# A change to a kernel

A Trainium2 kernel in raw Bass. Each change is traced through the code before it is run; then its result is given, and at the end why.

## The inputs

From the reference program:

~~~python
kernel_name = 'mk_gnn_preln_d2_gnn_r8_310ea3'
~~~

The reference program's inputs, by name, type and shape:

~~~text
x: float32 [6250, 64]
src: int32 [206250]
dst: int32 [206250]
L0_gnn_W1: float32 [64, 128]
L0_gnn_b1: float32 [128]
L0_gnn_W2: float32 [128, 128]
L0_gnn_b2: float32 [128]
L0_gnn_W3: float32 [128, 128]
L0_gnn_b3: float32 [128]
L0_gnn_W4: float32 [128, 64]
L0_gnn_b4: float32 [64]
L1_gnn_WM1: float32 [64, 128]
L1_gnn_bM1: float32 [128]
L1_gnn_WM2: float32 [128, 128]
L1_gnn_bM2: float32 [128]
L1_gnn_WM3: float32 [128, 64]
L1_gnn_bM3: float32 [64]
L1_gnn_WU1: float32 [128, 128]
L1_gnn_bU1: float32 [128]
L1_gnn_WU2: float32 [128, 128]
L1_gnn_bU2: float32 [128]
L1_gnn_WU3: float32 [128, 64]
L1_gnn_bU3: float32 [64]
~~~

## The kernel

This version passes the check below. Parts that the changes do not touch are left out, as marked.

~~~python
import numpy as np
import concourse.bass as bass
from concourse import mybir
from contextlib import ExitStack
FP32 = mybir.dt.float32
BF16 = mybir.dt.bfloat16
I32 = mybir.dt.int32
ALU = mybir.AluOpType
ACT = mybir.ActivationFunctionType
AX = mybir.AxisListType
P = 128
N = 6250
E = 206250
# ... lines 14 to 16 left out
NWP = -(-NW // 4) * 4
NB4 = NWP // 4
NT = -(-E // (P * P))
NCH = -(-E // P)
J = -(-(E // NW) // P) + 3
COLS = NT * P + 40
# ... lines 23 to 35 left out
SKIP = NT * P
# ... lines 37 to 46 left out
    def sem(self, name):
        self.sems.append(self.ctx.enter_context(self.nc.semaphore(f"{self.tag}_{name}")))
        return self.sems[-1]
# ... lines 50 to 55 left out
                def _(pool):
                    for s in self.sems:
                        pool.sem_clear(s)
        return self.ctx.__exit__(*error)
def group_pairs(eng, row):
    return eng.value_load(row[0:1, 2 * NW:2 * NW + 1], min_val=NW // 2 - 2, max_val=GMAX // 2 - 2) + 2
def sort_edges(nc, tag, src, dst, dram, row, left, load_rest):
    with ExitStack() as ctx:
        def sb(name, shape, dt):
            return ctx.enter_context(nc.sbuf_tensor(name, shape, dt))
        key = sb("key", [P, COLS], FP32)
        tile_of = sb("tile_of", [P, COLS], BF16)
        low = sb("low", [P, 2, COLS], BF16)
# ... lines 69 to 84 left out
        with Phase(nc, "columns") as ph:
            tmp = ph.sb
            srow = tmp("srow", [P, NT, P], I32)
            drow = tmp("drow", [P, NT, P], I32)
            bits = tmp("bits", [P, NT, P], I32)
            hi = tmp("hi", [P, NT, P], I32)
            rows = [tmp(n, [P, NT, P], FP32) for n in ("key_row", "tile_row", "slow_row", "dlow_row")]
            dhi = tmp("dhi", [P, NT, P], FP32)
            dmax = tmp("dmax", [P, NT], FP32)
            dmin = tmp("dmin", [P, NT], FP32)
            cid1 = tmp("cid1", [P, NT], FP32)
            wgrid = tmp("wgrid", [P, NW, NT], FP32)
            hit = tmp("hit", [P, 2, NW, NT], FP32)
            ends = tmp("ends", [P, 2, NW], FP32)
            span = tmp("span", [NW, 4], FP32)
            span_i = tmp("span_i", [NW, 2], I32)
            steps = tmp("steps", [NW, NCH // J + 1], FP32)
            stepped = tmp("stepped", [NW, NCH // J + 1], FP32)
            onesf = tmp("onesf", [NW, P], FP32)
            pairs_i = tmp("pairs_i", [1, 2], I32)
            pairs_f = tmp("pairs_f", [1, 1], FP32)
            pt = [ph.ps(f"pt{i}", [P, 4, P]) for i in range(4)]
            pe_ends = ph.ps("pe_ends", [NW, 2, P])
            pe_tot = ph.ps("pe_tot", [P, 1])
            loaded = ph.sem("edges_loaded")
            padded = ph.sem("padding_set")
# ... lines 111 to 117 stand in the diff
            table_out = ph.sem("table_written")
            table_in = ph.sem("table_read")
            table_done = ph.sem("table_ready")
            full = E // P
            in_last = full - (NT - 1) * P
            rest = E - full * P
            with nc.Block() as block:
                @block.sync
                def _(sp):
                    sp.wait_ge(padded, 2)
                    for edges, to in ((dst, drow), (src, srow)):
                        sp.dma_start(to[:, 0:NT - 1, :],
                                     edges[0:(NT - 1) * P * P].rearrange("(t c e) -> c t e", c=P, e=P)
                                     ).then_inc(loaded, 16)
                        sp.dma_start(to[0:in_last, NT - 1, :],
                                     edges[(NT - 1) * P * P:full * P].rearrange("(c e) -> c e", e=P)
                                     ).then_inc(loaded, 16)
                        if rest:
                            sp.dma_start(to[in_last:in_last + 1, NT - 1, 0:rest],
                                         edges[full * P:E].rearrange("(c e) -> c e", c=1)
                                         ).then_inc(loaded, 16)
                    load_rest(sp)
                    sp.wait_ge(table_done, 1)
                    sp.dma_start(dram["window"][:].rearrange("(w k) -> w k", k=2),
                                 span_i[:, :]).then_inc(table_out, 16)
                    sp.wait_ge(table_out, 16)
                    sp.dma_start(row[:, 0:2 * NW], dram["window"][:].rearrange("(o k) -> o k", o=1)
                                 ).then_inc(table_in, 16)
                    sp.wait_ge(table_in, 16)
                @block.gpsimd
                def _(pool):
                    nc.gpsimd.memset(drow[:, NT - 1, :], FAR).then_inc(padded, 1)
                    nc.gpsimd.memset(srow[:, NT - 1, :], 0).then_inc(padded, 1)
                    kw = dict(allow_small_or_imprecise_dtypes=True)
                    nc.gpsimd.iota(free[:, :], [[1, P]], 0, 0, **kw).then_inc(consts, 1)
                    nc.gpsimd.iota(part[:, :], [[0, 1]], 0, 1, **kw).then_inc(consts, 1)
                    nc.gpsimd.iota(window_no[:, :], [[1, NW]], 0, 0, **kw).then_inc(consts, 1)
                    nc.gpsimd.iota(minus64w[:, :], [[-64, NW]], 0, 0, **kw).then_inc(consts, 1)
                    nc.gpsimd.iota(cid1[:, :], [[P, NT]], 1, 1, **kw).then_inc(consts, 1)
                    nc.gpsimd.iota(wgrid[:, :, :], [[1, NW], [0, NT]], 0, 0, **kw).then_inc(consts, 1)
                    nc.gpsimd.iota(steps[:, :], [[J, NCH // J + 1]], 0, 0, **kw).then_inc(consts, 1)
                    nc.gpsimd.memset(ones[:, :], 1.0)
                    nc.gpsimd.memset(onesf[:, :], 1.0)
                    nc.gpsimd.memset(key[:, NT * P:COLS], float(FAR))
                    nc.gpsimd.memset(tile_of[:, NT * P:COLS], 0.0)
                    nc.gpsimd.memset(low[:, :, NT * P:COLS], 0.0).then_inc(consts, 1)
                    nc.gpsimd.iota(grid_a[:, :, :], [[1, NW], [0, J]], 0, 0, **kw)
                    nc.gpsimd.iota(tile_rb[:, :], [[RB, NW]], 0, 0, **kw)
                    nc.gpsimd.iota(lane_x[:, 0:1], [[0, 1]], -NW, 1, **kw)
                    nc.gpsimd.iota(grid_k[:, :, :], [[1, P], [0, J]], 0, 0, **kw)
                    nc.gpsimd.iota(grid_x[:, :, :], [[1, MAIN_X], [0, J]], 1, 0, **kw)
                    nc.gpsimd.iota(grid_r[:, :], [[1, SLOTS - MAIN]], MAIN_X + 1, 0, **kw).then_inc(grids, 1)
                @block.vector
                def _(dve):
# ... lines 172 to 178 left out
                    v.tensor_scalar(ident[:, :], free[:, :], part[:, 0:1], None, ALU.is_equal)
                    link(v.tensor_scalar(tri[:, :], free[:, :], part[:, 0:1], None, ALU.is_gt))
                    key_row, tile_row, slow_row, dlow_row = rows
                    dve.wait_ge(loaded, 96 if rest else 64)
                    link(v.tensor_scalar(hi[:, :, :], drow[:, :, :], 7, 6, ALU.logical_shift_right, ALU.logical_shift_left))
                    v.tensor_scalar(key_row[:, :, :], hi[:, :, :], 1.0, None, ALU.mult)
                    link(v.tensor_scalar(bits[:, :, :], srow[:, :, :], 7, None, ALU.logical_shift_right))
                    link(v.tensor_copy(tile_row[:, :, :], bits[:, :, :]))
                    link(v.tensor_scalar(dhi[:, :, :], hi[:, :, :], 1.0 / 64, None, ALU.mult))
                    link(v.tensor_tensor(key_row[:, :, :], key_row[:, :, :], tile_row[:, :, :], ALU.add))
                    link(v.tensor_scalar(bits[:, :, :], srow[:, :, :], 127, None, ALU.bitwise_and))
                    link(v.tensor_scalar(slow_row[:, :, :], bits[:, :, :], 1.0, None, ALU.add))
                    link(v.tensor_scalar(hi[:, :, :], drow[:, :, :], 127, None, ALU.bitwise_and))
                    link(v.tensor_scalar(dlow_row[:, :, :], hi[:, :, :], 1.0, None, ALU.add))
                    rows_done = done[0]
                    assert rows_done == ROWS_DONE
                    v.tensor_reduce(dmax[:, :], dhi[:, :, :], AX.X, ALU.max)
                    link(v.tensor_reduce(dmin[:, :], dhi[:, :, :], AX.X, ALU.min))
                    wide = [P, NW, NT]
                    v.tensor_tensor(hit[:, 0, :, :], dmax[:, None, :].broadcast_to(wide), wgrid[:, :, :], ALU.is_ge)
                    link(v.tensor_tensor(hit[:, 1, :, :], dmin[:, None, :].broadcast_to(wide), wgrid[:, :, :], ALU.is_le))
                    link(v.tensor_scalar(dmax[:, :], cid1[:, :], float(-1 - NT * P), None, ALU.add))
                    v.tensor_tensor(hit[:, 0, :, :], hit[:, 0, :, :], dmax[:, None, :].broadcast_to(wide), ALU.mult)
                    link(v.tensor_tensor(hit[:, 1, :, :], hit[:, 1, :, :], cid1[:, None, :].broadcast_to(wide), ALU.mult))
# ... lines 203 to 215 stand in the diff
                    link(v.tensor_scalar(span[:, 0:1], span[:, 0:1], float(NT * P), None, ALU.add))
                    link(v.tensor_tensor(span[:, 2:3], span[:, 1:2], span[:, 0:1], ALU.subtract))
                    link(v.tensor_scalar(stepped[:, :], steps[:, :], span[:, 2:3], None, ALU.is_lt))
                    link(v.tensor_reduce(span[:, 3:4], stepped[:, :], AX.X, ALU.add))
                    link(v.tensor_scalar(span[:, 3:4], span[:, 3:4], 1.0, None, ALU.max))
                    v.tensor_copy(span_i[:, 0:1], span[:, 0:1])
                    v.tensor_copy(span_i[:, 1:2], span[:, 3:4]).then_inc(table_done, 1)
                    v.engine_nop().then_inc(counted, 1)
                    dve.wait_ge(summed, 1)
                    link(v.tensor_scalar(pairs_i[:, 0:1], pe_tot[0:1, :], -3.0, None, ALU.add))
                    link(v.tensor_scalar(pairs_i[:, 1:2], pairs_i[:, 0:1], 1, None, ALU.logical_shift_right))
                    link(v.tensor_copy(pairs_f[:, 0:1], pairs_i[:, 1:2]))
# ... lines 228 to 239 stand in the diff
                    pe.wait_ge(step, ENDS_DONE)
                    for k in range(2):
                        nc.tensor.transpose(pe_ends[:, k, :], ends[:, k, :], ident[:, :]).then_inc(ends_turned, 1)
                    pe.wait_ge(counted, 1)
                    nc.tensor.matmul(pe_tot[:, :], onesf[:, :], span[:, 3:4], start=True, stop=True).then_inc(summed, 1)
        ph = sort_phase
        sb = ph.sb
        def pair(name, shape, dt):
            return [ph.sb(f"{name}{i}", shape, dt) for i in range(2)]
        stage_key = sb("stage_key", [P, 2, J], BF16)
        stage_tile = sb("stage_tile", [P, 2, J], BF16)
        stage_low = sb("stage_low", [P, 2, 2, J], BF16)
        stage_win = sb("stage_win", [P, 2, 1], FP32)
        bucket = sb("bucket", [P, 2, NW, J], BF16)
        bucket_kept = sb("bucket_kept", [P, 2, NW, J], BF16)
        place = pair("place", [P, P, J], BF16)
        cargo = pair("cargo", [P, 2, SLOTS, J], BF16)
        extra = pair("extra", [P, MAIN_X, J], BF16)
        low_main = pair("low_main", [P, 2, J], BF16)
        low_f = sb("low_f", [P, 2, J])
        resets = sb("resets", [P, NW, J])
        ranks = sb("ranks", [P, NW, J])
        picked = sb("picked", [P, NW, J])
        rank = sb("rank", [P, J])
# ... lines 264 to 284 left out
        sem = ph.sem
# ... lines 286 to 326 left out
        with nc.Block() as block:
            @block.scalar
            def _(act):
                registers = {n: act.alloc_register(f"act_{n}") for n in ("number", "column", "column_before", "window_before")}
                def value(name, least, most):
                    return act.snap(registers[name], min_val=least, max_val=most)
                def stage_key_of(col, w):
                    m = value("number", 1, GMAX)
                    act.wait_ge(bucketed, m)
                    nc.scalar.activation(stage_key[:, bass.ds((m + 1) & 1, 1), :].rearrange("p o j -> p (o j)"),
                                         key[:, bass.ds(col, J)], ACT.Identity,
                                         bias=minus64w[:, bass.ds(w, 1)]).then_inc(key_staged, 1)
                def stage_rest(m, col, w):
# ... lines 340 to 344 left out
                    nc.scalar.activation(of(stage_tile), tile_of[:, bass.ds(col, J)], ACT.Identity)
                    nc.scalar.activation(of(stage_win), window_no[:, bass.ds(w, 1)], ACT.Identity)
                    nc.scalar.activation(stage_low[:, bass.ds(b, 1), :, :].rearrange("p o k j -> p (o k) j"), low[:, :, bass.ds(col, J)],
                                         ACT.Identity).then_inc(staged, 1)
                    act.wait_ge(bucketed, m + 2)
                    act.wait_ge(cargoed, m)
                    nc.scalar.activation(bucket_kept[:, bass.ds(b, 1), :, :].rearrange("p o a j -> p (o a j)"),
                                         bucket[:, bass.ds(b, 1), :, :].rearrange("p o a j -> p (o a j)"),
                                         ACT.Identity).then_inc(bucket_copied, 1)
# ... lines 354 to 358 left out
                with act.Fori(0, NW) as w:
                    act.reg_mov(registers["column"], act.value_load(row[0:1, bass.ds(w * 2, 1)], min_val=0, max_val=NT * P))
                    n = act.value_load(row[0:1, bass.ds(w * 2 + 1, 1)], min_val=1, max_val=NCH // J + 1)
                    with act.Fori(0, n):
                        stage_key_of(value("column", 0, SKIP), w)
                        with act.If(value("number", 1, GMAX) > 1):
# ... lines 365 to 369 left out
                lone = act.snap((value("number", 1, GMAX) + 1) & 1, min_val=0, max_val=1)
                with act.If(lone > 0):
                    stage_key_of(SKIP, NW - 1)
                stage_before()
                with act.If(lone > 0):
                    stage_rest(value("number", 1, GMAX), SKIP, NW - 1)
            @block.gpsimd
            def _(pool):
# ... lines 378 to 390 left out
                def cargo_of(g, b, before, behind):
                    pool.wait_ge(rare_ready, g + 1)
                    pool.sem_inc(passed, 1)
                    rare = pool.value_load(meta[b][0:1, 1:2], min_val=0, max_val=RARE_BLOCKS)
# ... lines 395 to 398 left out
                    with pool.If(pool.snap(dirty[b], min_val=0, max_val=1) > 0):
                        nc.gpsimd.memset(cargo[b][:, :, MAIN:SLOTS, :], 0.0).then_inc(zeroed, 1)
                        pool.reg_mov(dirty[b], 0)
                    with pool.If(rare > 0):
                        done = pool.snap(copies, min_val=1, max_val=1 << 20)
# ... lines 404 to 416 left out
                    if behind:
# ... lines 418 to 427 left out
            def _(dve):
# ... lines 429 to 543 left out
                def group(g, b, before, behind):
# ... lines 545 to 550 left out
                    if behind:
# ... lines 552 to 555 left out
                    if behind == 2:
                        to_bucket(g + 2, b)
                    rows_and_slots(g, b, behind == 2)
# ... lines 559 to 568 left out
                v.tensor_tensor(left[:, :], left_f[:, 0:1], left_f[:, 1:2], ALU.max)
            @block.tensor
            def _(pe):
                def base(g, b):
                    pe.wait_ge(bucketed, g + 3)
                    if not (isinstance(g, int) and g < 2):
                        pe.wait_ge(resets_set, g - 1)
                    for j in range(J):
                        nc.tensor.matmul(ps_base[b][:, :], tri[:, :], bucket[:, b, :, j],
                                         start=(j == 0), stop=(j == J - 1))
                    for j in range(J):
                        last = nc.tensor.matmul(ps_cnt[b][:, :], ones[:, :], bucket[:, b, :, j],
                                                start=(j == 0), stop=(j == J - 1))
                    last.then_inc(based, 1)
                def permute(g, b):
                    pe.wait_ge(placed, g + 1)
                    pe.wait_ge(cargoed, g + 3)
                    pe.wait_ge(stage_free_pool, g + 3)
                    pe.wait_ge(sorted_out, g + 1)
                    for j in range(J):
                        last = nc.tensor.matmul(ps_sorted[b][:, :, :], place[b][:, :, j], cargo[b][:, :, :, j],
                                                start=(j == 0), stop=(j == J - 1))
                    last.then_inc(permuted, 1)
                def group(g, b, before, behind):
                    pe.wait_ge(picked_ready, g + 1)
                    pe.wait_ge(picked_by_pool, g + 1)
                    for i in range(NW // 7):
# ... lines 596 to 605 stand in the diff
                n = over_groups(pe, group)
                permute(n * 2 - 1, 1)
            @block.sync
            def _(sp):
                def store_columns(g, b):
                    sp.wait_ge(sorted_out, g + 3)
                    sp.dma_start(dram["main"][bass.ds(g, 1), :, :].rearrange("o p (k s) -> (o p) k s", k=2),
                                 sorted_sb[b][:, :, 0:MAIN]).then_inc(stored[b], 16)
                    sp.dma_start(dram["rare"][bass.ds(g, 1), :, :].rearrange("o p (k s) -> (o p) k s", k=2),
                                 sorted_sb[b][:, :, MAIN:SLOTS]).then_inc(rare_stored[b], 16)
                def store(g, b, before, behind):
                    sp.wait_ge(meta_ready, g + 1)
                    sp.dma_start(dram["meta"][bass.ds(g, 1), :, :].rearrange("o p k -> (o p) k"),
                                 meta[b][:, :]).then_inc(meta_stored[b], 16)
                    if before == 2:
                        store_columns(g - 2, b)
                for b in range(2):
                    sp.sem_inc(stored[b], 16)
                    sp.sem_inc(rare_stored[b], 16)
                n = over_groups(sp, store)
                for b in range(2):
                    store_columns(n * 2 - 2 + b, b)
                for b in range(2):
                    sp.wait_ge(stored[b], n * 16 + 16)
                    sp.wait_ge(rare_stored[b], n * 16 + 16)
                    sp.wait_ge(meta_stored[b], n * 16)
                sp.sem_inc(passed, 1)
def known_pairs(eng, row):
    return eng.value_load(row[0:1, 2 * NW + 1:2 * NW + 2], min_val=NW // 2 - 2, max_val=KEPT // 2 - 2) + 2
# ... lines 635 to 642 left out
def aggregate(nc, tag, dram, row, parts, width, acc, build):
    with Phase(nc, tag) as ph:
# ... lines 645 to 661 left out
        if build:
            grid4 = ph.sb("grid4", [P, P, 4], BF16)
# ... lines 664 to 666 left out
            grid_ready = ph.sem("grid_ready")
# ... lines 668 to 689 left out
        with nc.Block() as block:
            @block.sync
            def _(sp):
# ... lines 693 to 700 left out
                def load_counts(g, b):
                    for p in range(PIECES):
                        cs = slice(p * PIECE * 4, min(MAIN, (p + 1) * PIECE * 4))
# ... lines 704 to 716 left out
            def _(pool):
                if build:
                    nc.gpsimd.iota(grid4[:, :, :], [[1, P], [0, 4]], 1, 0,
                                   allow_small_or_imprecise_dtypes=True).then_inc(grid_ready, 1)
                def fetch_tiles(g, b):
                    pool.wait_ge(meta_in[b], (g - b) * 8 + 16)
                    pool.sem_inc(meta_seen, 1)
                    a = [pool.value_load(metas[b][0:1, NW + x, 0:1], min_val=0, max_val=NW - 1) for x in range(MAIN_X)]
                    if not at_start(g, 2):
                        pool.wait_ge(group_out, g - 1)
                    for x in range(MAIN_X):
                        last = nc.gpsimd.tensor_copy(
                            xtiles[b][:, x, :].bitcast(I32),
                            parts[:, bass.ds(a[x], 1), :, :].rearrange("p o t f -> p (o t f)").bitcast(I32))
                    last.then_inc(tiles_ready, 1)
                over_pairs(pool, row, fetch_tiles)
            @block.vector
            def _(dve):
                v = nc.vector
                wreg = dve.alloc_register(f"{tag}_window")
                def load_window(g, b):
                    dve.wait_ge(meta_in[b], (g - b) * 8 + 16)
                    dve.sem_inc(meta_seen, 1)
                    dve.reg_mov(wreg, dve.value_load(metas[b][0:1, 0, 2:3], min_val=0, max_val=NW - 1))
                def add_group(g, b):
                    w = dve.snap(wreg, min_val=0, max_val=NW - 1)
# ... lines 743 to 748 left out
                def one_hots(g, b):
                    dve.wait_ge(list_in[b], (g - b) * 8 + 16)
                    for k in range(B):
# ... lines 752 to 755 left out
                        v.tensor_tensor(hot[slot(k)][:, :, :, 0:len(c)], grid4[:, None, :, 0:len(c)].broadcast_to(shape),
# ... lines 757 to 765 left out
                if build:
                    dve.wait_ge(grid_ready, 1)
# ... lines 768 to 811 left out
            if build:
                @block.scalar
                def _(act):
                    def copy_counts(g, b):
                        if not at_start(g, 2):
                            act.wait_ge(group_out, g - 1)
                            act.wait_ge(kept[b], (g - b) * 8)
                        for k in range(B):
                            act.wait_ge(cnt_ready, g * B + k + 1)
                            c = columns(k)
                            nc.scalar.activation(cnts[b][:, c.start:c.stop, :], ps_cnts[slot(k)][:, 0:len(c), :],
                                                 ACT.Identity).then_inc(cnt_copied, 1)
                        act.wait_ge(cnt_copied, g * B + B)
                        act.dma_start(dram["counts"][bass.ds(g, 1), :, :].rearrange("o p k -> (o p) k"),
                                      cnts[b][:, :, :].rearrange("p c d -> p (c d)")).then_inc(kept[b], 16)
                    n = over_pairs(act, row, copy_counts)
                    for b in range(2):
                        act.wait_ge(kept[b], n * 16)
                    act.sem_inc(meta_seen, 1)
def aggregate_rest(nc, tag, dram, row, left, parts, width, acc):
    with Phase(nc, tag) as ph:
        meta = ph.sb("meta", [1, P, 4], I32)
        grid4 = ph.sb("grid4", [P, P, 4], BF16)
# ... lines 835 to 840 left out
        grid_ready = ph.sem("grid_ready")
# ... lines 842 to 851 left out
        def over_rest(eng, name, of_group, of_block):
            def registers(what):
                r = eng.alloc_register(f"{tag}_{name}_{what}")
                eng.reg_mov(r, 1)
                return r, lambda: eng.snap(r, min_val=1, max_val=1 << 24)
            (block_r, block_no), (group_r, group_no) = registers("blocks"), registers("groups")
            any_left = eng.value_load(left[0:1, 0:1], min_val=0, max_val=1)
            def groups(lo, hi, first_column, main_blocks):
                with eng.Fori(lo, hi) as g:
                    if name == "sp":
                        for s in seen.values():
                            eng.wait_ge(s, g + 1)
                        eng.dma_start(meta[:, :, :].rearrange("o p k -> o (p k)"),
                                      dram["meta"][bass.ds(g, 1), :, :].rearrange("o p k -> o (p k)")).then_inc(meta_in, 16)
                    eng.wait_ge(meta_in, g * 16 + 16)
                    eng.sem_inc(passed, 1)
                    blocks = eng.value_load(meta[0:1, 0, 1:2], min_val=0, max_val=RARE_BLOCKS) + main_blocks
                    with eng.If(blocks > 0):
                        of_group(g, group_no(), block_no())
                        eng.reg_add(group_r, group_r, 1)
                        with eng.Fori(0, blocks) as t:
                            of_block(t * 4 + first_column, block_no())
                            eng.reg_add(block_r, block_r, 1)
                    eng.sem_inc(seen[name], 1)
            with eng.If(any_left > 0):
                n = known_pairs(eng, row)
                groups(0, n * 2, MAIN, 0)
                more = eng.value_load(row[0:1, 2 * NW + 2:2 * NW + 3], min_val=0, max_val=GMAX)
                with eng.If(more > KEPT):
                    groups(KEPT, more, 0, MAIN_BLOCKS)
# ... lines 882 to 889 stand in the diff
            @block.sync
            def _(sp):
                def load_columns(g, number, m):
                    sp.wait_ge(added, m)
                    sp.dma_start(cols[:, :, 0:MAIN],
                                 dram["main"][bass.ds(g, 1), :, :].rearrange("o p (k s) -> (o p) k s", k=2)).then_inc(cols_in, 16)
                    sp.dma_start(cols[:, :, MAIN:SLOTS],
                                 dram["rare"][bass.ds(g, 1), :, :].rearrange("o p (k s) -> (o p) k s", k=2)).then_inc(cols_in, 16)
                over_rest(sp, "sp", load_columns, lambda column, m: None)
            @block.vector
            def _(dve):
# ... lines 901 to 909 stand in the diff
                    w = dve.snap(wreg, min_val=0, max_val=NW - 1)
                    v.tensor_tensor(hot[:, :, :, :], grid4[:, None, :, :].broadcast_to([P, 2, P, 4]),
                                    cols[:, :, None, bass.ds(column, 4)].broadcast_to([P, 2, P, 4]),
                                    ALU.is_equal).then_inc(hot_ready, 1)
                    dve.wait_ge(block_out, m)
                    v.tensor_reduce(total[:, :], ps_out[:, :, :].rearrange("p t f -> p f t"), AX.X,
                                    ALU.add).then_inc(totalled, 1)
                    dve.wait_ge(totalled, m)
                    to = acc[:, bass.ds(w, 1), :].rearrange("p o f -> p (o f)")
                    v.tensor_tensor(to, to, total[:, :], ALU.add).then_inc(added, 1)
                    dve.wait_ge(added, m + 1)
                    dve.sem_inc(passed, 1)
                over_rest(dve, "dve", start, add_block)
            @block.scalar
            def _(act):
                def copy_counts(column, m):
                    act.wait_ge(cnt_ready, m)
                    nc.scalar.activation(cnts[:, :, :], ps_cnts[:, :, :], ACT.Identity).then_inc(cnt_copied, 1)
                over_rest(act, "act", lambda g, number, m: None, copy_counts)
            @block.tensor
            def _(pe):
                def use(column, m):
                    pe.wait_ge(hot_ready, m)
                    for c in range(4):
                        last = nc.tensor.matmul(ps_cnts[:, c, :], hot[:, 0, :, c], hot[:, 1, :, c], start=True, stop=True)
                    last.then_inc(cnt_ready, 1)
                    tiles = []
                    for c in range(4):
                        a = pe.value_load(meta[0:1, bass.ds(column + c, 1), 0:1].rearrange("o s k -> o (s k)"),
                                          min_val=0, max_val=NW - 1)
                        tiles.append(parts[:, bass.ds(a, 1), :, :].rearrange("p o t f -> p (o t) f"))
                    pe.wait_ge(cnt_copied, m)
                    for c in range(4):
# ... lines 943 to 954 stand in the diff
        self.first, self.rest, self.second, self.third = (
            ph.sem(n) for n in ("part0_ready", "rest_ready", "part1_ready", "part2_ready"))
    def part0(self, act, q, w):
        self.nc.scalar.activation(self.parts[:, w, 0, :], self.x[:, w, :], ACT.Identity).then_inc(self.first, 1)
    def subtract0(self, dve, q, w):
        dve.wait_ge(self.first, q + 1)
        self.nc.vector.tensor_tensor(self.scratch[:, w, :], self.x[:, w, :], self.parts[:, w, 0, :],
                                     ALU.subtract).then_inc(self.rest, 1)
    def part1(self, act, q, w):
        act.wait_ge(self.rest, q + 1)
        self.nc.scalar.activation(self.parts[:, w, 1, :], self.scratch[:, w, :], ACT.Identity).then_inc(self.second, 1)
    def part2(self, pool, q, w):
        pool.wait_ge(self.second, q + 1)
        self.nc.gpsimd.tensor_tensor(self.parts[:, w, 2, :], self.scratch[:, w, :], self.parts[:, w, 1, :],
                                     ALU.subtract).then_inc(self.third, 1)
def normalize(nc, tag, x, out, scratch, parts=None):
    with Phase(nc, tag) as ph:
        stats = ph.sb("stats", [P, 5, NWP])
        eps = ph.sb("eps", [P, 1])
        eps_set = ph.sem("eps_set")
        summed = ph.sem("summed")
        averaged = ph.sem("averaged")
        centred = ph.sem("centred")
        squared = ph.sem("squared")
# ... lines 979 to 987 left out
            def _(dve):
                v = nc.vector
                def total(q, w):
                    v.tensor_reduce(stats[:, 0, w], x[:, w, :], AX.X, ALU.add).then_inc(summed, 1)
                def mean(q, w):
                    dve.wait_ge(summed, q + 1)
                    v.tensor_scalar(stats[:, 1, w], stats[:, 0, w], 1.0 / F, None, ALU.mult).then_inc(averaged, 1)
                def centre(q, w):
                    dve.wait_ge(averaged, q + 1)
                    v.tensor_tensor(out[:, w, :], x[:, w, :], wide(1, w), ALU.subtract).then_inc(centred, 1)
                def squares(q, w):
                    dve.wait_ge(squared, q + 1)
                    v.tensor_reduce(stats[:, 2, w], scratch[:, w, :], AX.X, ALU.add).then_inc(squares_summed, 1)
                def invert(q, w):
                    dve.wait_ge(rooted, q + 1)
                    v.reciprocal(stats[:, 4, w], stats[:, 3, w]).then_inc(inverted, 1)
                def scale(q, w):
                    dve.wait_ge(inverted, q + 1)
                    v.scalar_tensor_tensor(out[:, w, :], out[:, w, :], 0.0, wide(4, w), ALU.max, ALU.mult).then_inc(normalized, 1)
                v.memset(eps[:, :], 1e-5).then_inc(eps_set, 1)
                in_turn([total, mean, centre, squares, invert, scale] +
                        ([lambda q, w: split.subtract0(dve, q, w)] if split else []))
            @block.gpsimd
            def _(pool):
                def square(q, w):
                    pool.wait_ge(centred, q + 1)
                    nc.gpsimd.tensor_tensor(scratch[:, w, :], out[:, w, :], out[:, w, :], ALU.mult).then_inc(squared, 1)
                in_turn([square])
                if split:
                    in_turn([lambda q, w: split.part2(pool, q, w)])
            @block.scalar
            def _(act):
                def root(q, w):
                    act.wait_ge(squares_summed, q + 1)
                    nc.scalar.activation(stats[:, 3, w], stats[:, 2, w], ACT.Sqrt, bias=eps[:, 0:1], scale=1.0 / F).then_inc(rooted, 1)
                def part0(q, w):
                    act.wait_ge(normalized, q + 1)
                    split.part0(act, q, w)
                act.wait_ge(eps_set, 1)
                in_turn([root] + ([part0, lambda q, w: split.part1(act, q, w)] if split else []))
# ... lines 1028 to 1032 left out
            def _(act):
                in_turn([lambda q, w: split.part0(act, q, w), lambda q, w: split.part1(act, q, w)])
            @block.vector
            def _(dve):
                in_turn([lambda q, w: split.subtract0(dve, q, w)])
            @block.gpsimd
            def _(pool):
                in_turn([lambda q, w: split.part2(pool, q, w)])
def perceptron(nc, tag, ident, x, hidden, last, width, finish):
    with Phase(nc, tag) as ph:
# ... lines 1043 to 1052 left out
        turned = ph.sem(f"turned")
        copied = ph.sem(f"turned_copied")
# ... lines 1055 to 1059 left out
        def over_batches(eng, stages, ahead=()):
            def pair(n, now, next_):
                for s in stages:
# ... lines 1063 to 1073 left out
        with nc.Block() as block:
            @block.tensor
            def _(pe):
                def turn(n, b):
# ... lines 1078 to 1081 left out
                    last_.then_inc(turned, 1)
                def layer(m):
                    def run(n, b):
                        if m:
                            pe.wait_ge(relued[m - 1], n + 1)
                        else:
                            pe.wait_ge(copied, n + 3)
# ... lines 1089 to 1100 left out
            def _(pool):
                pool.sem_inc(copied, 2)
                def fetch(n, b):
                    pool.wait_ge(copied, n + 1)
                    nc.gpsimd.tensor_copy(xs[b][:, :, :], x[:, bass.ds(n * 4, 4), :]).then_inc(fetched, 1)
                over_batches(pool, [fetch])
            @block.scalar
            def _(act):
                def relu(m):
                    def run(n, b):
                        act.wait_ge(product[m], n + 1)
                        nc.scalar.activation(hid[b][m][:, :], ps_h[b][:, :], ACT.Relu, bias=hidden[m][1]).then_inc(relued[m], 1)
                    return run
                over_batches(act, [relu(m) for m in range(len(hidden))])
            @block.vector
            def _(dve):
                dve.sem_inc(finished, 2)
                def copy(n, b):
                    dve.wait_ge(turned, n + 1)
                    nc.vector.tensor_copy(xt[b][:, :].rearrange("p (c e) -> p c e", c=4), ps_t[b][:, :, :]).then_inc(copied, 1)
                def end(n, b):
                    dve.wait_ge(last_product, n + 1)
                    finish(dve, n, ps_f[b], finishing).then_inc(finished, 1)
                over_batches(dve, [copy, end], (copy,))
# ... lines 1125 to 1128 left out
def gnn(nc, a, out):
    with ExitStack() as ctx:
# ... lines 1131 to 1140 left out
        left = sb("left", [1, 1], I32)
        ident = sb("identity", [P, P])
        xres = sb("xres", [P, NWP, F])
        feat = sb("feat", [P, NWP, H])
# ... lines 1145 to 1158 left out
        with nc.sbuf_tensor("ramp", [P, P], FP32) as ramp, nc.sbuf_tensor("lane", [P, 1], FP32) as lane, nc.Block() as block:
            @block.gpsimd
            def _(pool):
                nc.gpsimd.memset(xres[:, whole:NWP, :], 0.0).then_inc(zeroed, 1)
                kw = dict(allow_small_or_imprecise_dtypes=True)
                nc.gpsimd.iota(ramp[:, :], [[1, P]], 0, 0, **kw).then_inc(idx, 1)
                nc.gpsimd.iota(lane[:, :], [[0, 1]], 0, 1, **kw).then_inc(idx, 1)
            @block.vector
            def _(dve):
                dve.wait_ge(idx, 2)
                nc.vector.tensor_scalar(ident[:, :], ramp[:, :], lane[:, 0:1], None, ALU.is_equal).then_inc(idx, 1)
                dve.wait_ge(idx, 3)
# ... lines 1171 to 1183 left out
        sort_edges(nc, "sort", a["src"], a["dst"], dram, row, left, load_rest)
        parts = sb("parts", [P, NWP, 3, H], BF16)
        parts64 = parts[:, :, :, :].rearrange("p w t f -> p (w t f)")[:, 0:NWP * 3 * F].rearrange(
            "p (w t f) -> p w t f", t=3, f=F)
        scratch = sb("scratch", [P, NWP, H])
# ... lines 1189 to 1203 left out
            def _(sp):
                sp.wait_ge(loaded, 16 * loads)
        normalize(nc, "norm0", xres[:, :, :], h64, scratch[:, :, 0:F], parts64)
        aggregate(nc, "sum0", dram, row, parts64, F, h64, build=True)
        aggregate_rest(nc, "sum0r", dram, row, left, parts64, F, h64)
# ... lines 1209 to 1212 left out
        aggregate_rest(nc, "sum1r", dram, row, left, parts[:, :, :, :], H, feat[:, :, :])
# ... lines 1214 to 1222 left out
        aggregate_rest(nc, "sum2r", dram, row, left, parts64, F, z64)
# ... lines 1224 to 1229 left out
            def _(sp):
                sp.dma_start(out[0:whole * P, :].rearrange("(w p) f -> p w f", p=P), xres[:, 0:whole, :]).then_inc(stored, 16)
                sp.dma_start(out[whole * P:N, :], xres[0:N - whole * P, whole, :]).then_inc(stored, 16)
                sp.wait_ge(stored, 32)
# ... lines 1234 to 1244 left out
        def _(dve):
            nc.vector.memset(x, 0.0)
# ... lines 1247 to 1259 left out
~~~

## The check

Each version is built for the chip and then run in the instruction-level simulator with its race detector on. The run must end, and the outputs must be finite and agree with the reference within bounds. A version can fail by a data race, a semaphore race, a deadlock, NaN or inf, wrong values, a read of memory that it has not written, or a refusal by the build. The simulator fills memory that was never written with NaN and refuses most reads of bytes that still belong to an earlier tile. The race detector takes semaphore waits and drains, with what follows from them, as order. Queue order serves between TensorE's matmuls and transposes, except in the row-tile case below; on another engine it does not order a compute instruction's write after an earlier compute instruction's read, whatever the distance. It also counts as data races, when nothing orders them, two engines on one PSUM bank and 32-partition quadrant, reads included; two matmuls from different row tiles of one tiling mode into one bank and quadrant; and two Pool instructions in which different Q7 cores both read or both write the same 16 partitions, the cores being counted from each operand's start partition. A wait on an engine's compute instruction covers its earlier compute instructions. Most reads of SBUF or PSUM bytes last written under another tensor's name are refused, padding included.

## Change 1, to the kernel above

~~~diff
--- before.py
+++ after.py
@@ -111,7 +111,7 @@
             consts = ph.sem("constants_ready")
             step = ph.sem("vector_steps")
             turned = ph.sem("columns_turned")
-            copied = ph.sem("columns_copied")
+            copied = [ph.sem(f"columns_copied{i}") for i in range(2)]
             ends_turned = ph.sem("ends_turned")
             counted = ph.sem("groups_counted")
             summed = ph.sem("groups_summed")
@@ -203,13 +203,13 @@
                     v.tensor_reduce(ends[:, 0, :], hit[:, 0, :, :], AX.X, ALU.min)
                     link(v.tensor_reduce(ends[:, 1, :], hit[:, 1, :, :], AX.X, ALU.max))
                     assert done[0] == ENDS_DONE
-                    for t in range(NT):
+                    for t in range(0, NT, 2):
                         dve.wait_ge(turned, t + 1)
                         c = slice(t * P, (t + 1) * P)
                         b = pt[t % 4]
                         v.tensor_copy(key[:, c], b[:, 0, :])
                         v.tensor_copy(tile_of[:, c], b[:, 1, :])
-                        v.tensor_copy(low[:, :, c], b[:, 2:4, :]).then_inc(copied, 1)
+                        v.tensor_copy(low[:, :, c], b[:, 2:4, :]).then_inc(copied[0], 1)
                     dve.wait_ge(ends_turned, 2)
                     v.tensor_reduce(span[:, 0:1], pe_ends[:, 0, :], AX.X, ALU.min)
                     link(v.tensor_reduce(span[:, 1:2], pe_ends[:, 1, :], AX.X, ALU.max))
@@ -228,12 +228,21 @@
                     v.tensor_copy(row[:, 2 * NW:2 * NW + 1], pairs_f[:, 0:1])
                     v.tensor_scalar(row[:, 2 * NW + 1:2 * NW + 2], pairs_f[:, 0:1], float(KEPT // 2 - 2), None, ALU.min)
                     v.tensor_scalar(row[:, 2 * NW + 2:2 * NW + 3], pairs_f[:, 0:1], 2.0, 4.0, ALU.mult, ALU.add).then_inc(table_done, 1)
+                @block.scalar
+                def _(act):
+                    for t in range(1, NT, 2):
+                        act.wait_ge(turned, t + 1)
+                        c = slice(t * P, (t + 1) * P)
+                        b = pt[t % 4]
+                        nc.scalar.activation(key[:, c], b[:, 0, :], ACT.Identity)
+                        nc.scalar.activation(tile_of[:, c], b[:, 1, :], ACT.Identity)
+                        nc.scalar.activation(low[:, :, c], b[:, 2:4, :], ACT.Identity).then_inc(copied[1], 1)
                 @block.tensor
                 def _(pe):
                     pe.wait_ge(step, ROWS_DONE)
                     for t in range(NT):
                         if t >= 4:
-                            pe.wait_ge(copied, t - 3)
+                            pe.wait_ge(copied[t % 2], (t - 4) // 2 + 1)
                         for k in range(4):
                             last = nc.tensor.transpose(pt[t % 4][:, k, :], rows[k][:, t, :], ident[:, :])
                         last.then_inc(turned, 1)
@@ -596,10 +605,10 @@
                         end = nc.tensor.matmul(ps_rank[:, :, :], ident[:, :], picked[:, 7 * i:7 * i + 7, :],
                                                start=(i == 0), stop=(i == NW // 7 - 1))
                     end.then_inc(summed, 1)
+                    if behind == 2:
+                        base(g + 2, b)
                     if before:
                         permute(g - 1, 1 - b)
-                    if behind == 2:
-                        base(g + 2, b)
                 pe.sem_inc(permuted, 2)
                 for b in range(2):
                     base(b, b)
@@ -882,8 +891,10 @@
         with nc.Block() as block:
             @block.gpsimd
             def _(pool):
-                nc.gpsimd.iota(grid4[:, :, :], [[1, P], [0, 4]], 1, 0,
-                               allow_small_or_imprecise_dtypes=True).then_inc(grid_ready, 1)
+                any_left = pool.value_load(left[0:1, 0:1], min_val=0, max_val=1)
+                with pool.If(any_left > 0):
+                    nc.gpsimd.iota(grid4[:, :, :], [[1, P], [0, 4]], 1, 0,
+                                   allow_small_or_imprecise_dtypes=True).then_inc(grid_ready, 1)
                 for s in seen.values():
                     pool.sem_inc(s, 1)
                 pool.sem_inc(added, 1)
@@ -901,9 +912,9 @@
                 v = nc.vector
                 wreg = dve.alloc_register(f"{tag}_window")
                 dve.reg_mov(wreg, 0)
-                dve.wait_ge(grid_ready, 1)
                 def start(g, number, m):
                     dve.reg_mov(wreg, dve.value_load(meta[0:1, 0, 2:3], min_val=0, max_val=NW - 1))
+                    dve.wait_ge(grid_ready, 1)
                     dve.wait_ge(cols_in, number * 32)
                     dve.sem_inc(passed, 1)
                 def add_block(column, m):
@@ -943,12 +954,12 @@
                         last = nc.tensor.matmul(ps_out[:, :, :], cnts[:, c, :], tiles[c], start=(c == 0), stop=(c == 3))
                     last.then_inc(block_out, 1)
                 over_rest(pe, "pe", lambda g, number, m: None, use)
-QUARTERS = [slice(NWP * i // 4, NWP * (i + 1) // 4) for i in range(4)]
+SHARES = [slice(NWP * i // 3, NWP * (i + 1) // 3) for i in range(3)]
 def in_turn(stages):
-    for t in range(len(QUARTERS) + len(stages) - 1):
+    for t in range(len(SHARES) + len(stages) - 1):
         for s in reversed(range(len(stages))):
-            if 0 <= t - s < len(QUARTERS):
-                stages[s](t - s, QUARTERS[t - s])
+            if 0 <= t - s < len(SHARES):
+                stages[s](t - s, SHARES[t - s])
 class Splitter:
     def __init__(self, nc, ph, x, parts, scratch):
         self.nc, self.x, self.parts, self.scratch = nc, x, parts, scratch
~~~

### Trace

1. Hunks in order.
- H1: `copied` becomes two semaphores, `copied[0]` and `copied[1]`.
- H2: the VectorE evacuation loop runs over even `t` only and increments `copied[0]`. It reads `pt[0]`, `pt[2]` and writes `key`, `tile_of`, `low`.
- H3: a new ScalarE block evacuates odd `t` from `pt[1]`, `pt[3]` and increments `copied[1]`. TensorE's wait becomes `copied[t % 2] >= (t - 4) // 2 + 1`.
- H4: in TensorE's `group`, `base(g + 2, b)` moves ahead of `permute(g - 1, 1 - b)`. Banks `ps_base`, `ps_cnt`, `ps_sorted`; semaphores `bucketed`, `resets_set`, `based`, `placed`, `cargoed`, `stage_free_pool`, `sorted_out`, `permuted`.
- H5: the `grid4` iota in `aggregate_rest` goes under `pool.If(any_left > 0)`, with a new `value_load` of `left` on GpSimd.
- H6: `dve.wait_ge(grid_ready, 1)` moves into `start`.
- H7: `in_turn` uses three shares instead of four quarters.

2. Counts. NT = ceil(206250 / 16384) = 13, since 12 × 16384 = 196608. Even t are 0, 2, …, 12 (7 trips), odd t are 1, …, 11 (6 trips). With 49 windows for N = 6250 (the line defining NW is left out; `NW // 7` fits), NWP = 52.

3. Reuse of `pt`. Does TensorE overwrite a bank before its reader is done?
- t=4 waits `copied[0] >= 1`: VectorE's t=0 trip, which read `pt[0]`.
- t=5 waits `copied[1] >= (1 // 2) + 1 = 1`: ScalarE's t=1 trip, `pt[1]`.
- t=7 waits `copied[1] >= 2`: t=3, `pt[3]`.
- t=11 waits `copied[1] >= 4`: trips 1, 3, 5, 7, the last being tile 7, `pt[3]`.
- t=12 waits `copied[0] >= 5`: trips 0, 2, 4, 6, 8, the last being tile 8, `pt[0]`.
Each increment sits on the third copy of the trip, and a wait on an engine's compute instruction covers its earlier compute instructions. Each semaphore has a single incrementing engine. `turned` is incremented only by TensorE and both readers wait `t + 1`.

4. Bank conflict. Each `pt[i]` is [128, 4, 128] fp32, 2048 bytes per partition, one bank's size. The four are allocated first in the phase, ahead of `pe_ends` and `pe_tot`. VectorE touches indices 0 and 2, ScalarE 1 and 3. The Trainium skill, PSUM — Partial Sum Buffer, states that ScalarE and VectorE collide only within one bank and quadrant; these tiles are a bank each, so the concurrent reads are on different banks.

5. Operands of the new activations. ScalarE may read PSUM. Outputs are SBUF: `key` fp32, `tile_of` and `low` bf16. `low[:, :, c]` is [128, 2, 128] and `b[:, 2:4, :]` is [128, 2, 128], with dim 0 the partition. The values in `tile_of` are at most 48 and in `low` at most 128, exact in bf16. `key` holds 64 × window + tile, an integer in fp32 passed through Identity with unit scale. Column ranges of the two engines are disjoint, and GpSimd's memsets cover `NT * P:COLS` only.

6. End of the phase. ScalarE's last trips (t=9, t=11, bringing `copied[1]` to 5 and 6) are waited on by no printed line. The old version likewise waited only up to `copied >= 9` of 13, but that settles nothing. What orders them is the end of the block and `Phase.__exit__`, where `pool.sem_clear(s)` runs in a separate block; lines 50 to 55 are left out. The readers of `key` are ScalarE activations in a later `nc.Block()`. On printed lines the clear and the readers lie across a block boundary from the writes, and no fault shows.

7. VectorE after the loop. `dve.wait_ge(ends_turned, 2)` follows t=12; TensorE reaches those transposes after t=12, needing `copied[0] >= 5` and `copied[1] >= 4`, both reachable from `turned` values already issued. VectorE then reads `pe_ends` while ScalarE may still read `pt[3]` for t=11. `pe_ends` is allocated after four full banks, so it lies in another bank.

8. H4, deadlock question. `base(g + 2, b)` waits `bucketed >= g + 5` and `resets_set >= g + 1`. The cycle would close if VectorE produced either only after something that needs `permute(g - 1)`. VectorE's `group` prints `to_bucket(g + 2, b)` ahead of `rows_and_slots(g, b, ...)`, after the work in lines 545 to 555, which is left out. ScalarE's `stage_key_of` waits only on `bucketed`. `stage_rest` waits `bucketed >= m + 2` and `cargoed >= m`, not `permuted`. GpSimd's cargo waits, which may involve `permuted`, are left out. With `pe.sem_inc(permuted, 2)` and `permute(g)` waiting `cargoed >= g + 3`, the pairs are double-buffered with an offset of 2. Cargo for group g reuses the buffer of g − 2, whose permute was issued in group g − 1, ahead of the moved call. No printed wait makes `bucketed >= g + 5` depend on `permute(g - 1)`.

9. H4, ordering question. Did `base(g + 2)` inherit order from waits inside `permute(g - 1)`? It overwrites `ps_base[b]` and `ps_cnt[b]`, last used for group g. `group` starts with `picked_ready >= g + 1` and `picked_by_pool >= g + 1`, and `base` itself waits `resets_set >= g + 1`, which is group g's index. These stay in front of the moved call. The waits now passed later are `placed >= g`, `cargoed >= g + 2` and `sorted_out >= g`, all for group g − 1, the other buffer. In the other direction, a wait on `based` no longer covers `permute(g - 1)`; `permuted` is still incremented by it, and which consumers wait on it is left out.

10. H5 and H6. `left` is written by `v.tensor_tensor(left[:, :], ...)` in the sort phase, several blocks earlier, and GpSimd's load only reads it. With `any_left` = 0 there is no iota, `over_rest` skips everything under `eng.If(any_left > 0)`, and nobody waits on `grid_ready`. With `any_left` = 1, `grid_ready` reaches 1 once. `of_group` (`start`) runs under `blocks > 0` before any `of_block`, so `dve.wait_ge(grid_ready, 1)` precedes the first read of `grid4` in `add_block`. The `sem_inc` lines on `seen` and `added` remain outside the `If` by indentation. If every group has zero blocks, the increment goes unwaited until the block ends.

11. H7. Shares are 0:17, 17:34, 34:52, covering all 52 windows without overlap. Each stage runs for q = 0, 1, 2, and a stage that waits does so for `q + 1`, which matches three increments per semaphore. On VectorE the order per t is deepest stage first. `squares(0)` at t=3 needs `centre(0)` from t=2 through GpSimd; `invert(0)` at t=4 needs `squares(0)`. ScalarE runs root(0), root(1), part0(0) in the order t=1: part0(0), root(1); part0(0) needs `scale(0)` at VectorE t=5. That trip runs scale(0), then invert(1), which needs root(1), issued after part0(0): satisfiable. Trip t=6 runs subtract0(0) after part0(0). GpSimd finishes all squares, needing centres through t=4, before `part2`. `subtract0(0)` writes `scratch` share 0 after `squares(0)` read it, ordered through `rooted`, `normalized` and `first`. `wide` is left out.

12. Weighing. No printed line shows a race, a cycle or an unwritten read. The riskiest new access is ScalarE's read of `pt[1]` and `pt[3]` against TensorE's rewrite, closed by `pe.wait_ge(copied[t % 2], (t - 4) // 2 + 1)`. The remaining doubt is the reorder in H4, whose counterpart waits are left out. The forecast is a pass.

Verdict before the run: it passes the check (chance of passing: 72 in 100).

### Result

The version passed the check.

## Why change 1 passed

A near version failed with a data race:

~~~text
PsumBankConflict: PSUM bank conflict (core 0): DVE READ(columns_pt0) and the earlier Activation READ(columns_pt0) both use PSUM bank 0, partitions 0-31, and nothing orders them: the earlier instruction is Activation instruction #1 and engine DVE is only synchronized with Activation instructions through #0.
Prior Instruction I-242 : ACT Activation wait:S[columns_columns_turned]>=1 out=[dt.bfloat16@low_set:[[3408, 128], [1704, 2], [1, 128]]] in=[dt.float32@columns_pt0_set+256:[[512, 128], [1, 256]], 0, 1, 0] func=ActivationFunctionType.Identity  update:S[columns_low_copied]++1
[cut]
~~~

From that version to this one:

~~~diff
--- before.py
+++ after.py
@@ -112,6 +112,5 @@
             step = ph.sem("vector_steps")
             turned = ph.sem("columns_turned")
-            copied = ph.sem("columns_copied")
-            low_copied = ph.sem("low_copied")
+            copied = [ph.sem(f"columns_copied{i}") for i in range(2)]
             ends_turned = ph.sem("ends_turned")
             counted = ph.sem("groups_counted")
@@ -205,10 +204,11 @@
                     link(v.tensor_reduce(ends[:, 1, :], hit[:, 1, :, :], AX.X, ALU.max))
                     assert done[0] == ENDS_DONE
-                    for t in range(NT):
+                    for t in range(0, NT, 2):
                         dve.wait_ge(turned, t + 1)
                         c = slice(t * P, (t + 1) * P)
                         b = pt[t % 4]
                         v.tensor_copy(key[:, c], b[:, 0, :])
-                        v.tensor_copy(tile_of[:, c], b[:, 1, :]).then_inc(copied, 1)
+                        v.tensor_copy(tile_of[:, c], b[:, 1, :])
+                        v.tensor_copy(low[:, :, c], b[:, 2:4, :]).then_inc(copied[0], 1)
                     dve.wait_ge(ends_turned, 2)
                     v.tensor_reduce(span[:, 0:1], pe_ends[:, 0, :], AX.X, ALU.min)
@@ -231,7 +231,11 @@
                 @block.scalar
                 def _(act):
-                    for t in range(NT):
+                    for t in range(1, NT, 2):
                         act.wait_ge(turned, t + 1)
-                        nc.scalar.activation(low[:, :, t * P:(t + 1) * P], pt[t % 4][:, 2:4, :], ACT.Identity).then_inc(low_copied, 1)
+                        c = slice(t * P, (t + 1) * P)
+                        b = pt[t % 4]
+                        nc.scalar.activation(key[:, c], b[:, 0, :], ACT.Identity)
+                        nc.scalar.activation(tile_of[:, c], b[:, 1, :], ACT.Identity)
+                        nc.scalar.activation(low[:, :, c], b[:, 2:4, :], ACT.Identity).then_inc(copied[1], 1)
                 @block.tensor
                 def _(pe):
@@ -239,6 +243,5 @@
                     for t in range(NT):
                         if t >= 4:
-                            pe.wait_ge(copied, t - 3)
-                            pe.wait_ge(low_copied, t - 3)
+                            pe.wait_ge(copied[t % 2], (t - 4) // 2 + 1)
                         for k in range(4):
                             last = nc.tensor.transpose(pt[t % 4][:, k, :], rows[k][:, t, :], ident[:, :])
~~~

The place most likely to break is the split of the PSUM evacuation between VectorE and ScalarE. Each `pt[i]` is [128, 4, 128] fp32, 2048 bytes per partition, a whole bank. The Trainium skill, PSUM — Partial Sum Buffer, states that two engines on one bank and quadrant collide, read against read included, even at disjoint columns.

The near version split each tile by columns. Both loops ran `for t in range(NT)` and waited only on `turned`. At t=0 VectorE read `b[:, 0, :]` and `b[:, 1, :]` while ScalarE read `pt[t % 4][:, 2:4, :]`. The message names that tensor and those engines: a DVE read and an Activation read of `columns_pt0`, bank 0, partitions 0-31, with I-242 reading from offset 256 into `low`. `copied` and `low_copied` held back TensorE, not the other reader. Message and skill page agree.

This version splits by tile. `range(0, NT, 2)` gives VectorE `pt[0]` and `pt[2]`; `range(1, NT, 2)` gives ScalarE `pt[1]` and `pt[3]`. Since 4 is even, `t % 4` keeps the parity of t, so each `pt` tile has one reader. `pe.wait_ge(copied[t % 2], (t - 4) // 2 + 1)` holds the rewrite until trip t − 4 has finished: t=12 waits for 5, the trips 0, 2, 4, 6, 8. A chip run: not run.

The trace in hindsight. Steps 3 and 4 decided it: correct wait counts, one reading engine per `pt` tile. Step 11 is false in "root(0), root(1), part0(0) in the order t=1: part0(0), root(1)": `reversed` issues root(0), part0(0), root(1). Its "scale(0), then invert(1), which needs root(1)" holds, so the closure stands. Step 9 is incomplete in its list of waits now passed later: `permute(g - 1)` also waits for `stage_free_pool` to reach g + 2, which the moved `base` call no longer follows. Steps 2, 6, 8 and 9 rested on left-out lines: NW, `Phase.__exit__`, and the waits in lines of `group`, `cargo_of` and `stage_rest`, whose lines 340 to 344 step 8 did not see when it said "not `permuted`". Steps 4 and 7 guessed bank placement from allocation order; the message confirms only `columns_pt0` in bank 0, in the near version. The pass settles, for this simulator run, the `base`/`permute` reorder and ScalarE's unwaited last trips. Which branch `any_left` took is not shown.

To carry over. When PSUM evacuation is shared between ScalarE and VectorE and nothing orders the two, check that the split goes by bank and not by columns of one bank, since two engines reading one bank and quadrant conflict when nothing orders them. Then recount the writer's wait against the trips of the engine that owns each bank.
